# A change to a kernel

A Trainium2 kernel in raw Bass. Each change is traced through the code before it is run; then its result is given, and at the end why.

## The inputs

From the reference program:

~~~python
kernel_name = 'mk_seq_postln_d1_jaxref_r4_78abd4'
~~~

The reference program's inputs, by name, type and shape:

~~~text
L0_attn_x: float32 [8, 1024, 256]
L0_attn_c_attn_w: float32 [768, 256]
L0_attn_c_attn_b: float32 [768]
L0_attn_q2l_w: float32 [32, 16]
L0_attn_q2l_b: float32 [32]
L0_attn_kv2l_w: float32 [32, 16]
L0_attn_kv2l_b: float32 [32]
L0_attn_l2o_w: float32 [16, 32]
L0_attn_l2o_b: float32 [16]
L0_attn_wqk_w: float32 [32, 32]
L0_attn_wqk_b: float32 [32]
L0_attn_cproj_w: float32 [256, 256]
L0_attn_cproj_b: float32 [256]
L0_ffn_gate_w: float32 [256, 8]
L0_ffn_w1: float32 [8, 256, 512]
L0_ffn_b1: float32 [8, 512]
L0_ffn_ln1_g: float32 [8, 512]
L0_ffn_ln1_b: float32 [8, 512]
L0_ffn_w2: float32 [8, 512, 256]
L0_ffn_b2: float32 [8, 256]
L0_ffn_ln_g: float32 [256]
L0_ffn_ln_b: float32 [256]
~~~

## The kernel

This version passes the check below. Parts that the changes do not touch are left out, as marked.

~~~python
from contextlib import ExitStack
import numpy as np
import concourse.bass as bass
from concourse import mybir
F32, F32R, BF16 = mybir.dt.float32, mybir.dt.float32r, mybir.dt.bfloat16
I32, U32 = mybir.dt.int32, mybir.dt.uint32
ACT = mybir.ActivationFunctionType
ALU = mybir.AluOpType
AX_X = mybir.AxisListType.X
P = 128
B, T, C = 8, 1024, 256
NH, HD, L = 16, 16, 32
HG = P // L
GROUPS = NH // HG
KC = C // P
TB = T // P
HALF = 512
E, H = 8, 512
FC = H // P
# ... lines 20 to 25 left out
BF16_BITS = ("mask", "before", "ones")
# ... lines 27 to 30 left out
UNITS = GROUPS * B
VW = HD + 1
def weight_phase(nc, dram, wts, consts, lat_dram, token_of_row, xs):
    with ExitStack() as ctx:
        sb = lambda name, shape, dt=F32: ctx.enter_context(nc.sbuf_tensor(name, shape, dt))
        sem = lambda name: ctx.enter_context(nc.semaphore(name))
# ... lines 37 to 41 left out
        lat_b = sb("lat_b", [P, 2])
        bv_rep = sb("bv_rep", [P, 2, P])
        kvb_rep = sb("kvb_rep", [P, 2, P])
        lo_b = sb("lo_b", [P, 1])
        wqk_raw = sb("wqk_raw", [P, P])
        qb_raw = sb("qb_raw", [P, 1])
        cproj_b = sb("cproj_b", [P, C])
        vo_m = sb("vo_m", [P, P])
        vo_b = sb("vo_b", [P, 2, P])
        lat_hi = sb("lat_hi", [P, KC, 2, NH * L], F32R)
        lat_lo = sb("lat_lo", [P, KC, 2, NH * L], F32R)
        lat_ps = [ctx.enter_context(nc.psum_tensor(f"lat_ps{i}", [P, HALF], F32)) for i in range(4)]
        vo_ps = [ctx.enter_context(nc.psum_tensor(f"vo_ps{i}", [P, HALF], F32)) for i in range(2)]
        m_ps = ctx.enter_context(nc.psum_tensor("m_ps", [P, HALF], F32))
        b_ps = ctx.enter_context(nc.psum_tensor("b_ps", [P, HALF], F32))
        x_raw = [xs["raw"], sb("x_raw1", [P, T])]
        x_loaded, x_split, tables_loaded = sem("x0_loaded"), sem("x0_split"), sem("tables_loaded")
        loaded, products_done, m_copied = sem("w_loaded"), sem("products_done"), sem("m_copied")
        lat_split, vo_hi_ready, split = sem("lat_split"), sem("vo_hi_ready"), sem("w_split")
        vo_b_ready, lat_kept = sem("vo_b_ready"), sem("lat_kept")
        block = ctx.enter_context(nc.Block())
        loads = [(wn, "w_nat"), (bd_lat, "bd_lat"), (kv_bd, "kv_bd"), (lo_bd, "lo_bd"), (b_cols, "b_cols"),
# ... lines 64 to 70 stand in the diff
                sp.dma_start(dst[:], dram[name]).then_inc(loaded, 16)
            for kc in range(KC):
                sp.dma_start(x_raw[kc][:], dram["xT"][0, P * kc:P * kc + P, :]).then_inc(x_loaded, 16)
            for dst, name in tables:
                sp.dma_start(dst[:], dram[name]).then_inc(tables_loaded, 16)
            sp.dma_start(token_of_row.rearrange("(p s) o -> p s o", p=P), dram["no_token"]).then_inc(tables_loaded, 16)
            sp.wait_ge(lat_split, 2 * KC)
            for g in range(GROUPS):
                sp.dma_start(lat_dram[g, :, :, :, 0, :],
                             lat_hi[:, :, :, P * g:P * g + P].bitcast(F32)).then_inc(lat_kept, 16)
            sp.wait_ge(lat_kept, 16 * 2 * GROUPS)
            sp.wait_ge(tables_loaded, 16 * len(tables) + 16)
        @block.scalar
        def _(act):
            act.wait_ge(lat_split, 4 * KC)
            for g in range(GROUPS):
                act.dma_start(lat_dram[g, :, :, :, 1, :],
                              lat_lo[:, :, :, P * g:P * g + P].bitcast(F32)).then_inc(lat_kept, 16)
            act.wait_ge(lat_kept, 16 * 2 * GROUPS)
        @block.tensor
        def _(pe):
            pe.wait_ge(loaded, 16 * len(loads))
# ... lines 93 to 112 left out
            for i in range(2):
                cols = slice(2 * P + P * i, 2 * P + P * i + P)
                nc.tensor.matmul(b_ps[:, cols], vo_m[:], bv_rep[:, i, :], start=True, stop=False)
                nc.tensor.matmul(b_ps[:, cols], lo_bd[:, 0, :], kvb_rep[:, 0, :], start=False, stop=False)
                last = nc.tensor.matmul(b_ps[:, cols], lo_bd[:, 1, :], kvb_rep[:, 1, :], start=False, stop=True)
# ... lines 118 to 144 left out
            dve.wait_ge(vo_hi_ready, KC)
            for kc in range(KC):
                nc.vector.tensor_tensor(wts["vo_lo"][:, kc, :], vo_ps[kc][:, 0:C],
                                        wts["vo_hi"][:, kc, :].bitcast(F32), ALU.subtract)
            dve.wait_ge(x_loaded, 16 * KC)
            for kc in range(KC):
                nc.vector.tensor_copy(xs["hi"][:, kc, :], x_raw[kc][:]).then_inc(x_split, 1)
            for kc in range(KC):
                dve.wait_ge(x_split, kc + 1)
                nc.vector.tensor_tensor(xs["lo"][:, kc, :], x_raw[kc][:], xs["hi"][:, kc, :].bitcast(F32),
                                        ALU.subtract).then_inc(x_split, 1)
            for side in range(2):
                nc.vector.tensor_scalar(wts["lat_bias"][:, side, :], b_ps[:, GROUPS * side:GROUPS * side + GROUPS],
                                        lat_b[:, side:side + 1], None, ALU.add)
            dve.wait_ge(products_done, 2 * KC + 3)
            nc.vector.tensor_tensor(wts["z_bias"][:], m_ps[:, 0:C], cproj_b[:], ALU.add).then_inc(split, 1)
            dve.wait_ge(split, 1)
            dve.wait_ge(x_split, 2 * KC)
PLACES = {
    "LAT": (-53.5, 0), "Uq": (-50.25, 0.875), "SWAPq": (-49.25, 0), "ROPEq": (-45, 0), "WQ": (-41.5, 1.625),
    "QL": (-41, 1.125), "STACKq": (-32.25, 0.875), "Uk": (-43.75, 0.625), "SWAPk": (-43, 0), "ROPEk": (-37.25, 0.5),
    "KH": (-34.75, 1.75), "KL": (-33.75, 1.875), "STACKk": (-29.75, 6.375), "S": (-27.75, 22.375), "MT": (-4.5, 0),
    "MD": (-3.25, 0), "PV": (5.25, 2), "OE": (11.5, 15.625), "PACK": (24.75, 0), "RCP": (28.75, 0), "INV": (31.25, 0),
    "Y": (36.5, 0), "X": (-60.75, 2.5), "V": (-23.5, 1.5), "RES": (4.5, 0), "ZB": (10.75, 0), "C": (39.5, 1),
    "NORM": (43.5, 0), "NX": (49.25, 0.75), "ZT": (53.5, 1.5), "G": (54.5, 1.5), "STORE": (68.25, 0),
    "R": (66.5, 0.375), "E": (72, 0), "CNT": (72.25, 0.375), "SCAT": (77, 3.5)}
def attention_phase(nc, dram, wts, consts, xs, lat_dram, inv_dram, x1_dram, token_of_row, routes, tail, attention,
                    ffn):
    with ExitStack() as ctx:
        sb = lambda name, shape, dt=F32: attention.enter_context(nc.sbuf_tensor(name, shape, dt))
        sem = lambda name: ctx.enter_context(nc.semaphore(name))
        lat_w = sb("lat_w", [P, KC, 2, 2, P], F32R)
        x_raw, x_hi, x_lo = xs["raw"], xs["hi"], xs["lo"]
        u = [sb(f"u{s}", [P, T]) for s in range(2)]
        u_rot = [sb(f"u_rot{s}", [P, T]) for s in range(2)]
        hi = u_rot
        q_stack = [sb("q_stack_a", [3 * L + 2, 2, HG, HALF], F32R), sb("q_stack_b", [3 * L + 2, 3, HG, HALF], F32R)]
        k_stack = sb("k_stack", [3 * L + 2, 2, HG, T], F32R)
        v_ones = sb("v_ones", [P, 2, TB, NH, VW])
        probs = sb("probs", [P, 2, HG, 2 * HALF])
        neg_part = sb("neg_part", [P, 2, HG * TB // 2])
        neg_max = sb("neg_max", [P, 2, HG * TB])
        max_hi = sb("max_hi", [HG * TB, P], F32R)
        max_lo = sb("max_lo", [HG * TB, P], F32R)
        o_sb, sums, inv, inv_rep, y_T = (tail[k] for k in ("o_sb", "sums", "inv", "inv_rep", "y_T"))
        z, z_T, z_stats, z_mv, z_ve, z_rstd = (tail[k] for k in ("z", "z_T", "z_stats", "z_mv", "z_ve", "z_rstd"))
        half, logits, rank, base = (tail[k] for k in ("half", "logits", "rank", "base"))
        before, ones, chosen, first, second = (tail[k] for k in ("before", "ones", "chosen", "first", "second"))
        top, best, slot_f, slot, ids_f, ids = (tail[k] for k in ("top", "best", "slot_f", "slot", "ids_f", "ids"))
        gap, gap_exp, gap_sum = (tail[k] for k in ("gap", "gap_exp", "gap_sum"))
        weight = ids.bitcast(F32)[:, :, :, 2]
        flat = lambda m: m.rearrange("p t e -> p (t e)")
        over_tiles = lambda m: m.unsqueeze(2).to_broadcast([P, TB, E])
        over_experts = lambda m: m[:].unsqueeze(1).to_broadcast([P, TB, E])
        ring = [ctx.enter_context(nc.psum_tensor(f"ring{i}", [P, HALF], F32)) for i in range(4)]
        sc = [attention.enter_context(nc.psum_tensor(f"scores_T{i}", [P, HALF], F32)) for i in range(3)]
        o_ps = attention.enter_context(nc.psum_tensor("o_ps", [P, HALF], F32))
        x_loaded, x_hi_ready, x_lo_ready = sem("x_loaded"), sem("x_hi_ready"), sem("x_lo_ready")
        lat_loaded, res_loaded = sem("lat_loaded"), sem("res_loaded")
        ring_full = sem("ring_full")
        u_ready = [sem("u_ready_q"), sem("u_ready_k")]
        rot_loaded = [sem("rot_q"), sem("rot_k")]
        cos_done, sin_done = [sem("cos_q"), sem("cos_k")], [sem("sin_q"), sem("sin_k")]
        rope_done = [sem("rope_q_done"), sem("rope_k_done")]
        q_hi_ready, q_lo_ready = sem("q_hi_ready"), sem("q_lo_ready")
        k_hi_ready, k_lo_ready = sem("k_hi_ready"), sem("k_lo_ready")
        stacked = [[sem("stacked_qa"), sem("stacked_qb")], [sem("stacked_ka"), sem("stacked_kb")]]
# ... lines 212 to 217 stand in the diff
        z_biased, z_ready, stats_ready, mv_ready = sem("z_biased"), sem("z_ready"), sem("stats_ready"), sem("mv_ready")
        ve_ready, rstd_ready, x1_ready, x1_stored = sem("ve_ready"), sem("rstd_ready"), sem("x1_ready"), sem("x1_stored")
        z_T_ready, logits_ready, tables = sem("z_T_ready"), sem("logits_ready"), sem("tables")
        routed, chosen_set, scattered = sem("routed"), sem("chosen_set"), sem("scattered")
        gap_exp_ready = sem("gap_exp_ready")
        def step_blocks(s):
            c, pair = STEPS[s]
            blocks = [(kb, max(HALF * c, P * kb), HALF * (c + 1) - max(HALF * c, P * kb)) for kb in pair]
            return c, [(kb, q0, w, slice(HALF - w, HALF) if j == 0 else slice(HALF, HALF + w))
                       for j, (kb, q0, w) in enumerate(blocks)]
        row_parts = [(h, qb, 0) for qb in range(TB) for h in range(HG)]
        row_parts += [(h, qb, 1) for qb in range(4, TB) for h in range(HG)]
        s_place = {it: i for i, it in enumerate(row_parts)}
        s_cost = [150 + min(HALF, P * (qb + 1) - HALF * part) for _, qb, part in row_parts]
        s_share = [sum(s_cost[:i]) / sum(s_cost) for i in range(len(row_parts))]
        row_buf = lambda n, part: n % (2, 3)[part]
        diag_place = {(s, h): HG * i + h for i, s in enumerate(DIAG_STEPS) for h in range(HG)}
        def unit_items(n):
            b, g = n // GROUPS, n % GROUPS
            at = [(HG * s + h, ("B", n, s, h)) for s in range(6) for h in range(HG)]
            def put(name, *items):
                first, pace = PLACES[name]
                at.extend((first + pace * i, it) for i, it in enumerate(items))
            put("LAT", ("LAT", n))
            for side, letter in enumerate("qk"):
                put("U" + letter, ("U", n, side, 0), ("U", n, side, 1))
                put("SWAP" + letter, ("SWAP", n, side))
                put("ROPE" + letter, *[("ROPE", n, side, *x) for x in ((0, 0), (0, 1), (1, 0), (0, 2), (1, 1), (1, 2))])
                put("STACK" + letter, ("STACK", n, side, 0), ("STACK", n, side, 1))
            put("WQ", ("WQ", n, 0), ("WQ", n, 1))
            put("QL", ("QL", n, 0), ("QL", n, 1))
            put("KH", ("KH", n, 0), ("KH", n, 1))
            put("KL", ("KL", n, 0), ("KL", n, 1))
            first, width = PLACES["S"]
            at += [(first + width * s_share[i], ("S", n) + it) for i, it in enumerate(row_parts)]
            put("MT", ("MT", n))
            put("MD", ("MD", n))
# ... lines 255 to 260 stand in the diff
                put("Y", ("Y", n))
            if g == 0 and b:
                put("X", *[("X", b, kc) for kc in range(KC)])
            if g == 0:
                put("V", *[("V", b, i) for i in range(TB // 2)])
            if g == 2:
                put("RES", ("RES", b))
                put("ZB", ("ZB", b))
            if g == GROUPS - 1:
                for name in ("C", "NX", "G"):
                    put(name, *[(name, b, tb) for tb in range(TB)])
                first, pace = PLACES["ZT"]
                ahead = 1 if b == B - 1 else 0
                at += [(first - ahead + pace * tb, ("ZT", b, tb)) for tb in range(TB)]
                put("NORM", ("NORM", b))
                put("STORE", ("STORE", b))
                put("R", *[("R", b, i) for i in range(R_STEPS)])
                put("E", ("E", b))
                put("CNT", ("CNT", b))
                put("SCAT", *[("SCAT", b, k, tb) for k in range(2) for tb in range(TB)])
            if n == 0:
                at.append((-25, ("TABLES", 0)))
            return [(24 * n + place, it) for place, it in at]
        def is_late(it):
            return (it[0] == "Y" and it[1] == UNITS - 1
                    or it[0] in ("C", "NORM", "NX", "ZT", "G", "STORE", "R", "E", "CNT", "SCAT") and it[1] == B - 1)
        R_STEPS, R_CHOSEN, R_GAP, R_COUNTED = 25, 12, 13, 15
        items = [it for _, it in sorted((p for n in range(UNITS) for p in unit_items(n)), key=lambda p: p[0])]
        main, late = [it for it in items if not is_late(it)], [it for it in items if is_late(it)]
        items = main + late
        RING = ("S", "U", "WQ", "MT", "C", "ZT", "G", "V", "CNT")
        ring_place = {it: i for i, it in enumerate(it for it in items if it[0] in RING)}
        def freed(it):
# ... lines 294 to 304 left out
            if kind == "CNT":
# ... lines 306 to 309 left out
        def sync_items(sp, items):
            for it in items:
# ... lines 312 to 326 left out
                    s = it[2]
                    sp.wait_ge(u_ready[s], 2 * n + 2)
                    sp.dma_start(u_rot[s][0:P // 2, :], u[s][P // 2:P, :]).then_inc(rot_loaded[s], 16)
                    sp.dma_start(u_rot[s][P // 2:P, :], u[s][0:P // 2, :]).then_inc(rot_loaded[s], 16)
                elif kind == "STACK":
                    side, part = it[2:]
                    cols = slice(HALF * part, HALF * part + HALF)
                    sp.wait_ge((q_lo_ready, k_lo_ready)[side], 2 * n + part + 1)
                    held = n - (3 if side == 0 and part == 1 else 2)
                    if held >= 0:
                        sp.wait_ge(sc_full, 48 * held + ((16, 48), (32, 48))[side][part])
                    dst = q_stack[part][:, row_buf(n, part)] if side == 0 else k_stack[:, n % 2, :, cols]
                    for i, src in enumerate(((hi[0], hi[0], u[0]), (hi[1], u[1], hi[1]))[side]):
                        sp.dma_start(dst[i:3 * L:3].bitcast(F32), src[:, cols]).then_inc(stacked[side][part], 16)
                elif kind == "MD":
                    for i, (src, signal) in enumerate(((max_hi, max_hi_ready), (max_lo, max_lo_ready))):
                        sp.wait_ge(signal, n + 1)
                        for part in range(2):
                            sp.dma_start(q_stack[part][3 * L + i:3 * L + i + 1, row_buf(n, part)].bitcast(F32),
                                         src[HALF // P * HG * part:HALF // P * HG * (part + 1), :].bitcast(F32)
                                         ).then_inc(max_row, 16)
                elif kind == "PACK":
# ... lines 349 to 360 stand in the diff
                    if n >= 2:
                        sp.wait_ge(y_ready, n // 2)
                    row = P // 2 * (n % 2)
                    sp.dma_start(inv_rep[row:row + P // 2, :],
                                 inv_dram[n].unsqueeze(1).to_broadcast([HG, HD, T])).then_inc(inv_spread, 16)
                elif kind == "RES":
                    if n:
                        sp.wait_ge(x1_stored, 16 * n)
                        sp.wait_ge(logits_ready, TB * n)
                    sp.dma_start(z[:], dram["x"][n].rearrange("(tb p) c -> p tb c", p=P)).then_inc(res_loaded, 16)
                elif kind == "STORE":
                    sp.wait_ge(x1_ready, TB * n + TB)
                    sp.dma_start(x1_dram[n].rearrange("(tb p) c -> p tb c", p=P), z[:]).then_inc(x1_stored, 16)
        def tensor_items(pe, items):
            for it in items:
                kind, n = it[:2]
                if kind in RING:
                    place = ring_place[it]
                    out = ring[place % 4]
                    if place >= 4:
                        pe.wait_ge(*freed(ring_users[place - 4]))
                if kind == "B":
                    s, h = it[2:]
                    t = 2 * (24 * n + HG * s + h)
                    if s == 0 and h == 0:
                        pe.wait_ge(max_row, 64 * n + 64)
                        if n == 0:
                            pe.wait_ge(consts_set, 3)
                    c, blocks = step_blocks(s)
                    for j, (kb, q0, w, cols) in enumerate(blocks):
                        if t + j >= 3:
                            pe.wait_ge(exp_done, t + j - 2)
# ... lines 393 to 398 stand in the diff
                    c, blocks = step_blocks(s)
                    kb, q0, w, cols = blocks[j]
                    if j == 0 and s in DIAG_STEPS:
                        pe.wait_ge(kept, 16 * n + diag_place[s, HG - 1] + 1)
                    elif j == 0:
                        pe.wait_ge(exp_done, 2 * (24 * n + HG * s + HG))
                    if s == 0 and g == 0 and j == 0:
                        pe.wait_ge(v_ready, TB // 2 * (b + 1))
                    if s in (0, 2) and j == 0 and 2 * n + c:
                        pe.wait_ge(o_moved, 2 * n + c)
                    for h in range(HG):
                        last = nc.tensor.matmul(o_ps[32 * h:32 * h + VW, q0 - HALF * c:HALF],
                                                v_ones[:, b % 2, kb, HG * g + h, :], probs[:, s % 2, h, cols],
                                                start=kb == 0, stop=kb == 4 * c + 3)
                    last.then_inc(pv_done, 1)
                elif kind == "V":
                    if it[2] == 0 and n:
                        pe.wait_ge(x_lo_ready, KC * n)
                    for j in range(2):
                        t = slice(P * (2 * it[2] + j), P * (2 * it[2] + j) + P)
                        terms = [(a, w_, kc) for kc in range(KC) for a, w_ in
                                 ((x_hi, wts["vo_hi"]), (x_hi, wts["vo_lo"]), (x_lo, wts["vo_hi"]))]
# ... lines 421 to 424 left out
                elif kind == "U":
# ... lines 426 to 430 left out
                    cols = slice(HALF * part, HALF * part + HALF)
                    terms = [(w_, a, kc) for kc in range(KC) for w_, a in ((0, x_hi), (0, x_lo), (1, x_hi))]
                    for i, (w_, a, kc) in enumerate(terms):
                        last = nc.tensor.matmul(out[:], lat_w[:, kc, side, w_, :], a[:, kc, cols],
                                                start=i == 0, stop=i == 5)
                    last.then_inc(ring_full, 1)
                elif kind == "WQ":
                    part = it[2]
                    pe.wait_ge(rope_done[0], 2 * n + part + 1)
                    nc.tensor.matmul(out[:], wts["wqk"][:], u[0][:, HALF * part:HALF * part + HALF],
                                     start=True, stop=True).then_inc(ring_full, 1)
                elif kind == "S":
# ... lines 443 to 450 left out
                    k0, k1 = HALF * part, min(HALF * part + HALF, P * (qb + 1))
                    nc.tensor.matmul(out[:, 0:k1 - k0], q_stack[qb // 4][0:3 * L, row_buf(n, qb // 4), h, P * (qb % 4):P * (qb % 4) + P],
                                     k_stack[0:3 * L, n % 2, h, k0:k1], start=True, stop=True).then_inc(ring_full, 1)
                elif kind == "MT":
                    pe.wait_ge(max_taken, 48 * n + 48)
                    nc.tensor.transpose(out[0:HG * TB, 0:P], neg_max[:, n % 2, :],
                                        consts["ident"][:]).then_inc(ring_full, 1)
                elif kind == "C":
                    tb = it[2]
                    if tb == 0:
                        pe.wait_ge(y_ready, 2 * n + 2)
# ... lines 462 to 465 left out
                elif kind == "ZT":
                    tb = it[2]
                    pe.wait_ge(x1_ready, TB * n + tb + 1)
                    for kc in range(KC):
                        last = nc.tensor.transpose(out[:, P * kc:P * kc + P], z[:, tb, P * kc:P * kc + P],
                                                   consts["ident"][:])
# ... lines 472 to 479 left out
                elif kind == "CNT":
# ... lines 481 to 489 left out
        def scalar_items(act, items):
            for it in items:
# ... lines 492 to 495 left out
                if kind == "B":
                    s, h = it[2:]
                    t = 2 * (24 * n + HG * s + h)
                    if h == 0 and 6 * n + s >= 2:
                        act.wait_ge(pv_done, 2 * (6 * n + s - 1))
                    for j, (_, _, w, cols) in enumerate(step_blocks(s)[1]):
                        act.wait_ge(sc_full, t + j + 1)
                        nc.scalar.activation(probs[:, s % 2, h, cols], sc[(t + j) % 3][:, HALF - w:HALF],
                                             ACT.Exp).then_inc(exp_done, 1)
                elif kind == "U":
# ... lines 506 to 510 left out
                    nc.scalar.activation(u[side][:, HALF * part:HALF * part + HALF], src[:], ACT.Identity,
                                         bias=wts["lat_bias"][:, side, n % GROUPS:n % GROUPS + 1]
                                         ).then_inc(u_ready[side], 1)
                elif kind == "WQ":
                    cols = slice(HALF * it[2], HALF * it[2] + HALF)
                    act.wait_ge(ring_full, place + 1)
                    nc.scalar.activation(hi[0][:, cols].bitcast(F32R), src[:], ACT.Identity,
                                         bias=wts["q_bias"][:, 0:1]).then_inc(q_hi_ready, 1)
                elif kind == "KH":
                    cols = slice(HALF * it[2], HALF * it[2] + HALF)
                    act.wait_ge(rope_done[1], 2 * n + it[2] + 1)
                    nc.scalar.activation(hi[1][:, cols].bitcast(F32R), u[1][:, cols],
                                         ACT.Identity).then_inc(k_hi_ready, 1)
                elif kind == "MT":
# ... lines 525 to 527 left out
                    nc.scalar.activation(max_hi[:], src[0:HG * TB, 0:P], ACT.Identity).then_inc(max_hi_ready, 1)
                elif kind == "OE":
                    c = it[2]
                    act.wait_ge(pv_done, 12 * n + (4, 12)[c])
                    if c == 0 and n:
                        act.wait_ge(packed, 64 * n)
                        act.wait_ge(sums_loaded, 16 * n)
                    if n == 0 and c == 0:
                        act.wait_ge(consts_set, 3)
                    nc.scalar.activation(o_sb[:, HALF * c:HALF * c + HALF], o_ps[:], ACT.Identity).then_inc(o_moved, 1)
                elif kind == "V":
# ... lines 539 to 542 left out
                    nc.scalar.activation(v_ones[:, n % 2, 2 * i:2 * i + 2, :, 0:HD],
# ... lines 544 to 563 left out
        def route_step(b, i):
# ... lines 565 to 588 left out
            counts = ring[ring_place["CNT", b] % 4]
# ... lines 590 to 610 left out
            if i == 23:
                return nc.vector.reciprocal(weight[:, 0, :], gap_sum[:])
            return nc.vector.tensor_tensor(weight[:, 1, :], weight[:, 0, :], gap_exp[:], ALU.mult)
        def vector_items(dve, items):
            for it in items:
# ... lines 616 to 631 left out
                elif kind == "QL":
                    part = it[2]
                    cols = slice(HALF * part, HALF * part + HALF)
                    src = ring[ring_place["WQ", n, part] % 4]
                    dve.wait_ge(q_hi_ready, 2 * n + part + 1)
                    nc.vector.scalar_tensor_tensor(out=u[0][:, cols].bitcast(F32R), in0=src[:],
                                                   scalar=wts["q_bias"][:, 0:1], in1=hi[0][:, cols],
                                                   op0=ALU.add, op1=ALU.subtract).then_inc(q_lo_ready, 1)
                elif kind == "KL":
                    part = it[2]
                    cols = slice(HALF * part, HALF * part + HALF)
                    dve.wait_ge(k_hi_ready, 2 * n + part + 1)
                    nc.vector.tensor_tensor(u[1][:, cols].bitcast(F32R), u[1][:, cols], hi[1][:, cols],
                                            ALU.subtract).then_inc(k_lo_ready, 1)
                elif kind == "S":
                    h, qb, part = it[2:]
                    w = min(HALF, P * (qb + 1) - HALF * part)
                    col = slice(16 * (qb // 4) + 4 * h + qb % 4, 16 * (qb // 4) + 4 * h + qb % 4 + 1)
                    part_col = slice(4 * h + qb % 4, 4 * h + qb % 4 + 1)
                    dve.wait_ge(ring_full, place + 1)
                    if qb >= 4 and part == 0:
                        nc.vector.tensor_reduce(neg_part[:, n % 2, part_col], src[:], AX_X, ALU.max,
                                                negate=True).then_inc(max_taken, 1)
                    else:
                        if part == 1:
                            dve.wait_ge(max_taken, 48 * n + s_place[h, qb, 0] + 1)
                        nc.vector.tensor_tensor_reduce(
                            out=src[:, 0:w], in0=src[:, 0:w], in1=consts["mask"][:, HALF - w:HALF], scale=-1.0,
                            scalar=neg_part[:, n % 2, part_col] if part else -NEG, op0=ALU.add, op1=ALU.min,
                            accum_out=neg_max[:, n % 2, col]).then_inc(max_taken, 1)
                elif kind == "MT":
# ... lines 663 to 669 stand in the diff
                    nc.vector.reciprocal(inv[:], sums[:]).then_inc(inv_ready, 1)
                elif kind == "C":
                    tb = it[2]
                    done = TB * n + tb + 1
                    dve.wait_ge(ring_full, place + 1)
                    if tb == 0:
                        dve.wait_ge(z_biased, n + 1)
                    nc.vector.tensor_tensor(z[:, tb, :], src[:, 0:C], z[:, tb, :], ALU.add).then_inc(z_ready, 1)
                    dve.wait_ge(z_ready, done)
                    nc.vector.bn_stats(z_stats[:, tb, :], z[:, tb, :]).then_inc(stats_ready, 1)
                    dve.wait_ge(stats_ready, done)
                    nc.vector.bn_aggr(z_mv[:, tb, :], z_stats[:, tb, :]).then_inc(mv_ready, 1)
                elif kind == "NX":
                    tb = it[2]
                    if tb == 0:
                        dve.wait_ge(rstd_ready, n + 1)
                    nc.vector.tensor_scalar(z[:, tb, :], z[:, tb, :], z_mv[:, tb, 0:1], z_rstd[:, tb:tb + 1],
                                            ALU.subtract, ALU.mult).then_inc(x1_ready, 1)
                elif kind == "G":
                    tb = it[2]
                    dve.wait_ge(ring_full, place + 1)
                    if tb == 0 and n:
                        dve.wait_ge(routed, R_STEPS * n)
                    nc.vector.tensor_copy(logits[:, tb, :], src[:, 0:E]).then_inc(logits_ready, 1)
                elif kind == "R":
# ... lines 695 to 703 left out
                    if i == 13:
                        dve.wait_ge(ring_full, ring_place["CNT", n] + 1)
# ... lines 706 to 716 left out
        def rope_step(engine, ops, n, s, part, op):
            cols = slice(HALF * part, HALF * part + HALF)
            done = 2 * n + part + 1
            if op == 0:
                engine.wait_ge(rot_loaded[s], 32 * n + 32)
                ops.tensor_tensor(u[s][:, cols], u[s][:, cols], consts["cos"][:, cols],
                                  ALU.mult).then_inc(cos_done[s], 1)
            elif op == 1:
                ops.tensor_tensor(u_rot[s][:, cols], u_rot[s][:, cols], consts["sin"][:, cols],
                                  ALU.mult).then_inc(sin_done[s], 1)
            else:
                engine.wait_ge(cos_done[s], done)
                engine.wait_ge(sin_done[s], done)
                ops.tensor_tensor(u[s][:, cols], u[s][:, cols], u_rot[s][:, cols],
                                  ALU.add).then_inc(rope_done[s], 1)
        def gpsimd_items(pool, items, zero):
            for it in items:
# ... lines 734 to 737 left out
                elif kind == "B":
                    s, h = it[2:]
                    if s in DIAG_STEPS:
                        w = step_blocks(s)[1][0][2]
                        pool.wait_ge(exp_done, 2 * (24 * n + HG * s + h + 1))
                        both = probs[:, s % 2, h, HALF - w:HALF + w].rearrange("p (j q) -> p j q", j=2)[:, :, 0:P]
                        nc.gpsimd.affine_select(both, both, [[0, 2], [1, P]], ALU.is_ge, zero, base=0,
                                                channel_multiplier=-1).then_inc(kept, 1)
                elif kind == "Y":
                    pool.wait_ge(inv_spread, 16 * n + 16)
                    pool.wait_ge(packed, 64 * n + 64)
                    pair = n % GROUPS // 2
                    nc.gpsimd.tensor_tensor(y_T[:, pair, :], y_T[:, pair, :], inv_rep[:], ALU.mult).then_inc(y_ready, 1)
# ... lines 751 to 765 left out
                elif kind == "SCAT":
# ... lines 767 to 798 left out
        sb = lambda name, shape, dt=F32: scratch.enter_context(nc.sbuf_tensor(name, shape, dt))
# ... lines 800 to 823 left out
        norm_at, scat_at = late.index(("NORM", B - 1)), late.index(("SCAT", B - 1, 0, 0))
# ... lines 825 to 898 left out
    sb = lambda name, shape, dt=F32: ctx.enter_context(nc.sbuf_tensor(name, shape, dt))
# ... lines 900 to 904 left out
def expert_phase(nc, experts, routes, tail, x1_rows, token_of_row, y_rows):
    with ExitStack() as ctx:
        sb = lambda name, shape, dt=F32: ctx.enter_context(nc.sbuf_tensor(name, shape, dt))
        sem = lambda name: ctx.enter_context(nc.semaphore(name))
# ... lines 909 to 916 left out
        g = [tail["o_sb"][:, H * a:H * a + H].rearrange("p (f t) -> p f t", f=FC) for a in range(2)]
# ... lines 918 to 920 left out
        ps = lambda name: [ctx.enter_context(nc.psum_tensor(f"{name}{a}", [P, HALF], F32)) for a in range(2)]
# ... lines 922 to 932 left out
        y_full, y_ready, half_set = sem("y_full"), sem("y_ready"), sem("e_half_set")
        block = ctx.enter_context(nc.Block())
        tile = lambda k: 0 <= k < MAX_TILES
        pairs = [slice(0, 2), slice(2, 4)]
        @block.gpsimd
        def _(pool):
            pool.wait_ge(half_set, 1)
            for k in range(-6, MAX_TILES + 2):
# ... lines 941 to 953 left out
                if tile(k - 2):
                    j = k - 2
                    pool.wait_ge(y_ready, j + 1)
# ... lines 957 to 972 left out
        def _(pe):
            def expert(j):
                return pe.value_load(routes["expert"][0:1, j:j + 1], min_val=0, max_val=E - 1)
            for k in range(-4, MAX_TILES + 1):
                if tile(k):
# ... lines 978 to 980 left out
                    for f in range(FC):
                        last = nc.tensor.transpose(ht_ps[k % 2][:, P * f:P * f + P], h_norm[k % 3][:, P * f:P * f + P],
                                                   routes["ident"][:])
                    last.then_inc(ht_full, 1)
                if tile(k - 1):
                    j = k - 1
                    e = expert(j)
                    if j >= 2:
                        pe.wait_ge(y_ready, j - 1)
# ... lines 990 to 998 left out
                if tile(k + 4):
# ... lines 1000 to 1003 left out
                    for kc in range(KC):
                        last = nc.tensor.transpose(xt_ps[j % 2][:, P * kc:P * kc + P], x_in[j % 4][:, P * kc:P * kc + P],
                                                   routes["ident"][:])
# ... lines 1007 to 1021 left out
        def _(act):
            for k in range(-4, MAX_TILES + 1):
# ... lines 1024 to 1037 left out
                if tile(k - 1):
# ... lines 1039 to 1043 left out
                    nc.scalar.activation(y_out[j % 4], y_ps[j % 2][:, 0:C], ACT.Identity,
                                         scale=tok[:, j % 16, 2:3].bitcast(F32)).then_inc(y_ready, 1)
# ... lines 1046 to 1092 left out
def combine_phase(nc, dram, routes, x1_rows, y_rows, out):
    with ExitStack() as ctx:
        sb = lambda name, shape, dt=F32: ctx.enter_context(nc.sbuf_tensor(name, shape, dt))
        sem = lambda name: ctx.enter_context(nc.semaphore(name))
# ... lines 1097 to 1110 left out
        banks = lambda name: [[ctx.enter_context(nc.psum_tensor(f"{name}{a}_{i}", [P, HALF], F32)) for i in range(CG // 2)]
# ... lines 1112 to 1149 left out
        def _(pe):
            for n in range(n_groups):
                if n < n_groups:
# ... lines 1153 to 1155 left out
                    for t in range(CG):
                        nc.tensor.matmul(f(n, t), routes["ident"][:], x1[n % AHEAD][:, t, :], start=True, stop=False)
                        pe.wait_ge(summed, CG * n + t + 1)
                        nc.tensor.matmul(f(n, t), routes["ident"][:], y[0][n % AHEAD][:, t, :], start=False,
# ... lines 1160 to 1163 left out
                if n < n_groups:
                    if n >= 2:
                        pe.wait_ge(v_done, CG * (n - 1))
                    for t in range(CG):
                        nc.tensor.matmul(xb(n, t), routes["ident"][:], x1[n % AHEAD][:, t, :], start=True, stop=False)
                        nc.tensor.matmul(xb(n, t), pick[:], b_rows[:], start=False, stop=True).then_inc(xb_ready, 1)
        @block.vector
        def _(dve):
# ... lines 1172 to 1186 left out
            def invert(i, n):
                d = n % 2
                dve.wait_ge(sd_done[i], n + 1)
                nc.vector.reciprocal(guess[:, i, :], sd[:, i, d, :]).then_inc(guessed[i], 1)
# ... lines 1191 to 1276 left out
                        act.wait_ge(stored[d], 16 * (m // 2))
                    for t in range(CG):
                        nc.scalar.activation(o[d][:, t, :], v[d][:, t, :], ACT.Identity,
                                             bias=nmr[:, 1, d, t:t + 1],
                                             scale=rstd[:, 1, d, t:t + 1]).then_inc(out_ready, 1)
def tail_buffers(ctx, nc):
    sb = lambda name, shape, dt=F32: ctx.enter_context(nc.sbuf_tensor(name, shape, dt))
    return {"o_sb": sb("o_sb", [P, T]), "sums": sb("sums", [P, L]), "inv": sb("inv", [P, L]),
            "inv_rep": sb("inv_rep", [P, T]), "y_T": sb("y_T", [P, 2, T]), "z": sb("z", [P, TB, C]),
            "z_T": sb("z_T", [P, C]), "z_stats": sb("z_stats", [P, TB, 6]), "z_mv": sb("z_mv", [P, TB, 2]),
            "z_ve": sb("z_ve", [P, TB]), "z_rstd": sb("z_rstd", [P, TB]), "half": sb("a_minus_half", [P, TB]),
            "logits": sb("logits", [P, TB, E]), "rank": sb("rank", [P, E]), "base": sb("base", [P, E]),
            "before": sb("before", [P, P], BF16), "ones": sb("ones_bf", [P, P], BF16),
            "chosen": sb("chosen", [P, TB + 1, E], BF16), "first": sb("first", [P, TB, E]),
            "second": sb("second", [P, TB, E]), "top": sb("top", [P, 2, TB]), "best": sb("best", [P, TB]),
            "slot_f": sb("slot_f", [P, 2, TB]), "ids_f": sb("ids_f", [P, 2, TB, 2]),
            "slot": sb("slot", [P, 2, TB], I32), "ids": sb("ids", [P, 2, TB, 3], I32),
            "gap": sb("gap", [P, TB]), "gap_exp": sb("gap_exp", [P, TB]), "gap_sum": sb("gap_sum", [P, TB]),
            "cproj": sb("cproj_w", [P, KC, C]), "z_bias": sb("z_bias", [P, C]),
            "gate": sb("gate_w", [P, KC, E])}
def attention_weights(ctx, nc, routes, tail):
    sb = lambda name, shape, dt=F32: ctx.enter_context(nc.sbuf_tensor(name, shape, dt))
    wts = {"lat_bias": sb("lat_bias", [P, 2, GROUPS]), "vo_hi": sb("vo_hi", [P, KC, C], F32R),
# ... lines 1300 to 1306 stand in the diff
    dram = {k: ap.bitcast(BF16) if k in BF16_BITS else ap for k, ap in dram.items()}
    x1 = nc.dram_tensor("x1", (B, T, C), F32).ap()
    token_of_row = nc.dram_tensor("token_of_row", (ROWS, 3), I32).ap()
    y_rows = nc.dram_tensor("y_rows", (2 * B * T + ROWS, C), F32).ap()
    lat = nc.dram_tensor("lat_split", (GROUPS, P, KC, 2, 2, P), F32).ap()
    inv = nc.dram_tensor("inv_sums", (UNITS, HG, T), F32).ap()
    with ExitStack() as ctx:
        sb = lambda name, shape, dt=F32: ctx.enter_context(nc.sbuf_tensor(name, shape, dt))
        routes = {"ident": sb("ident", [P, P])}
        tail = tail_buffers(ctx, nc)
        with ExitStack() as ffn, ExitStack() as attention:
            wts, consts, xs = attention_weights(attention, nc, routes, tail)
            weight_phase(nc, dram, wts, consts, lat, token_of_row, xs)
            experts = attention_phase(nc, dram, wts, consts, xs, lat, inv, x1, token_of_row, routes, tail, attention,
                                      ffn)
            expert_phase(nc, experts, routes, tail, x1.rearrange("b t c -> (b t) c"), token_of_row, y_rows)
        combine_phase(nc, dram, routes, x1.rearrange("b t c -> (b t) c"), y_rows, out.rearrange("b t c -> (b t) c"))
def ffn_layouts(a):
    w1, w2 = a["L0_ffn_w1"], a["L0_ffn_w2"]
    p = np.arange(P)
    cols = lambda m: m.reshape(E, FC, P).transpose(2, 1, 0)
    return {
        "gate": a["L0_ffn_gate_w"].reshape(KC, P, E).transpose(1, 0, 2),
        "w1": w1.reshape(E, KC, P, H).transpose(2, 0, 1, 3).reshape(P, E, KC * H),
        "w2": w2.reshape(E, FC, P, C).transpose(2, 0, 1, 3).reshape(P, E, FC * C), "b1": a["L0_ffn_b1"], "b2": a["L0_ffn_b2"],
        "ln1_g": cols(a["L0_ffn_ln1_g"]), "ln1_b": cols(a["L0_ffn_ln1_b"]),
        "ln_g": np.repeat(a["L0_ffn_ln_g"][None], P, 0), "ln_b": np.repeat(a["L0_ffn_ln_b"][None], P, 0),
        "rank": np.repeat(np.arange(E, 0, -1, dtype=np.float32)[None], P, 0),
        "limit": np.repeat(P * np.arange(TILES, dtype=np.float32)[None], P, 0),
        "slot_no": np.repeat(np.arange(MAX_TILES, dtype=np.float32)[None], P, 0),
        "tile_row": np.repeat(P * np.arange(MAX_TILES, dtype=np.float32)[None], P, 0),
        "ids_f": (P * np.arange(TB)[None, None, :, None] + p[:, None, None, None]
                  + B * T * np.arange(2)[None, :, None, None] * np.arange(2)[None, None, None]).astype(np.float32),
        "base": np.repeat(CAP * np.arange(E, dtype=np.float32)[None], P, 0),
        "no_token": np.stack([np.zeros(ROWS), 2 * B * T + np.arange(ROWS), np.zeros(ROWS)],
                             1).astype(np.int32).reshape(P, ROWS // P, 3),
        "before": bf16_bits(p[:, None] < p[None]),
        "ones": bf16_bits(np.ones((P, P))), "rows2": np.repeat((p[:, None] < 2).astype(np.float32), P, 1),
    }
def latent_rows():
    p = np.arange(P)
    return 2 * (p % (P // 2) // HG) + p // (P // 2), p % HG
def rope_tables():
    inv = (np.float32(1.0) / np.float32(10000.0) ** (np.arange(0, L, 2, dtype=np.float32) / np.float32(L)))
    freq = np.outer(np.arange(T, dtype=np.float32), inv.astype(np.float32)).astype(np.float32)
    cos = np.repeat(np.cos(freq), 2, axis=1).T
    sin = np.repeat(np.sin(freq), 2, axis=1).T * np.tile(np.array([-1, 1], np.float32), L // 2)[:, None]
    latent, _ = latent_rows()
    return cos[latent].astype(np.float32), sin[latent].astype(np.float32)
def block_diag(a, n):
    out = np.zeros((n * a.shape[0], n * a.shape[1]), a.dtype)
    for i in range(n):
        out[i * a.shape[0]:(i + 1) * a.shape[0], i * a.shape[1]:(i + 1) * a.shape[1]] = a
    return out
def bf16_bits(a):
    return (np.ascontiguousarray(a, dtype=np.float32).view(np.uint32) >> 16).astype(np.uint16)
def layouts(i):
    a = {k: np.asarray(v) for k, v in i.items()}
    rows = lambda m: np.ascontiguousarray(m.reshape(-1, P, m.shape[-1]).transpose(1, 0, 2))
    q2l, kv2l, l2o = a["L0_attn_q2l_w"], a["L0_attn_kv2l_w"], a["L0_attn_l2o_w"]
    latent, head = latent_rows()
    unit_cols = np.concatenate([L * (HG * u + head) + latent for u in range(2)])
    bq = a["L0_attn_c_attn_b"].reshape(6, P)
    wqk = a["L0_attn_wqk_w"]
# ... lines 1371 to 1376 stand in the diff
        "w_nat": rows(a["L0_attn_c_attn_w"]),
        "bd_lat": np.stack([block_diag(q2l.T, 8)[:, unit_cols], block_diag(kv2l.T, 8)[:, unit_cols]], 1),
        "kv_bd": rows(block_diag(kv2l, 8)), "lo_bd": rows(block_diag(l2o.T, 8)),
        "b_cols": np.ascontiguousarray(bq.T),
        "lat_b": np.stack([a["L0_attn_q2l_b"][latent], a["L0_attn_kv2l_b"][latent]], 1),
        "bv_rep": np.ascontiguousarray(np.repeat(bq[4:6].T[:, :, None], P, 2)),
        "kvb_rep": rows(np.repeat(np.tile(a["L0_attn_kv2l_b"], 8)[:, None], P, 1)),
        "lo_b": np.tile(a["L0_attn_l2o_b"], 8)[:, None],
# ... lines 1385 to 1391 stand in the diff
def kernel(**inputs):
    import concourse.bacc as bacc
    from concourse.bass_utils import run_bass_kernel_spmd
    nc = bacc.Bacc("TRN2", target_bir_lowering=False, num_devices=1)
    arrays = layouts(inputs)
    dram = {k: nc.dram_tensor("in_" + k, v.shape, mybir.dt.from_np(v.dtype), kind="ExternalInput").ap()
            for k, v in arrays.items()}
    out = nc.dram_tensor("out", (B, T, C), F32, kind="ExternalOutput").ap()
    build(nc, dram, out)
    r = run_bass_kernel_spmd(nc, [{"in_" + k: v for k, v in arrays.items()}], core_ids=[0])
    return r.results[0]["out"]
~~~

## The check

Each version is built for the chip and then run in the instruction-level simulator with its race detector on. The run must end, and the outputs must be finite and agree with the reference within bounds. A version can fail by a data race, a semaphore race, a deadlock, NaN or inf, wrong values, a read of memory that it has not written, or a refusal by the build. The simulator fills memory that was never written with NaN and refuses most reads of bytes that still belong to an earlier tile. The race detector takes semaphore waits and drains, with what follows from them, as order. Queue order serves between TensorE's matmuls and transposes, except in the row-tile case below; on another engine it does not order a compute instruction's write after an earlier compute instruction's read, whatever the distance. It also counts as data races, when nothing orders them, two engines on one PSUM bank and 32-partition quadrant, reads included; two matmuls from different row tiles of one tiling mode into one bank and quadrant; and two Pool instructions in which different Q7 cores both read or both write the same 16 partitions, the cores being counted from each operand's start partition. A wait on an engine's compute instruction covers its earlier compute instructions. Most reads of SBUF or PSUM bytes last written under another tensor's name are refused, padding included.

## Change 1, to the kernel above

~~~diff
--- before.py
+++ after.py
@@ -64,7 +64,7 @@
                  (lat_b, "lat_b"), (bv_rep, "bv_rep"), (kvb_rep, "kvb_rep"), (lo_b, "lo_b"),
                  (wqk_raw, "wqk_bd"), (qb_raw, "wqk_b"), (wts["cproj"], "cproj"), (cproj_b, "cproj_b")]
         tables = [(wts["gate"], "gate"), (consts["cos"], "cos"), (consts["sin"], "sin"),
-                  (consts["ident"], "ident"), (consts["mask"], "mask")]
+                  (consts["ident"], "ident"), (consts["mask"], "mask"), (consts["sums_of"], "sums_of")]
         @block.sync
         def _(sp):
             for dst, name in loads:
@@ -212,6 +212,7 @@
         consts_set, half_set, v_ready = sem("consts_set"), sem("a_half_set"), sem("v_ready")
         max_taken, max_hi_ready, max_lo_ready, max_row = (sem("max_taken"), sem("max_hi_ready"), sem("max_lo_ready"),
                                                           sem("max_row"))
+        sums_copied = sem("sums_copied")
         sc_full, exp_done, kept, pv_done = sem("sc_full"), sem("exp_done"), sem("kept"), sem("pv_done")
         o_moved, packed, sums_loaded, inv_ready = sem("o_moved"), sem("packed"), sem("sums_loaded"), sem("inv_ready")
         inv_kept, inv_spread, y_ready = sem("inv_kept"), sem("inv_spread"), sem("y_ready")
@@ -255,6 +256,8 @@
             put("PV", *[("PV", n, s, j) for s in range(6) for j in range(2)])
             put("OE", ("OE", n, 0), ("OE", n, 1))
             put("PACK", ("PACK", n))
+            if n == UNITS - 1:
+                put("PACK", ("SUMS", n))
             put("RCP", ("RCP", n))
             put("INV", ("INV", n))
             if n % 2:
@@ -349,12 +352,13 @@
                     sp.wait_ge(o_moved, 2 * n + 2)
                     if n % 4 == 0 and n >= 4:
                         sp.wait_ge(z_ready, TB * (n // GROUPS))
-                    sp.dma_start(sums[:], o_sb[HD:P:32, :]).then_inc(sums_loaded, 16)
+                    if n < UNITS - 1:
+                        sp.dma_start(sums[:], o_sb[HD:P:32, :]).then_inc(sums_loaded, 16)
                     for h in range(HG):
                         row = P // 2 * (n % 2) + HD * h
                         sp.dma_start(y_T[row:row + HD, n % GROUPS // 2, :],
                                      o_sb[32 * h:32 * h + HD, :]).then_inc(packed, 16)
-                elif kind == "INV":
+                elif kind == "INV" and n < UNITS - 1:
                     sp.wait_ge(inv_ready, n + 1)
                     sp.dma_start(inv_dram[n].rearrange("h (j i) -> (h j) i", i=L), inv[:]).then_inc(inv_kept, 16)
                     sp.wait_ge(inv_kept, 16 * n + 16)
@@ -393,6 +397,12 @@
                         nc.tensor.matmul(sc[(t + j) % 3][:, HALF - w:HALF], k_stack[:, n % 2, h, P * kb:P * kb + P],
                                          q_stack[c][:, row_buf(n, c), h, q0 - HALF * c:q0 - HALF * c + w],
                                          start=True, stop=True).then_inc(sc_full, 1)
+                elif kind == "SUMS":
+                    pe.wait_ge(exp_done, 48 * UNITS)
+                    for part in range(2):
+                        pe.wait_ge(o_moved, 2 * n + part + 1)
+                        nc.tensor.matmul(sc[part][:, :], consts["sums_of"][:], o_sb[:, HALF * part:HALF * part + HALF],
+                                         start=True, stop=True).then_inc(sums_copied, 1)
                 elif kind == "PV":
                     s, j = it[2:]
                     b, g = n // GROUPS, n % GROUPS
@@ -663,7 +673,13 @@
                     dve.wait_ge(max_hi_ready, n + 1)
                     nc.vector.tensor_tensor(max_lo[:], src[0:HG * TB, 0:P], max_hi[:].bitcast(F32),
                                             ALU.subtract).then_inc(max_lo_ready, 1)
-                elif kind == "RCP":
+                elif kind == "SUMS":
+                    dve.wait_ge(y_ready, n // 2)
+                    for part in range(2):
+                        cols = slice(HALF * part, HALF * part + HALF)
+                        dve.wait_ge(sums_copied, part + 1)
+                        nc.vector.reciprocal(inv_rep[P // 2:P, cols], sc[part][P // 2:P, :]).then_inc(inv_spread, 8)
+                elif kind == "RCP" and n < UNITS - 1:
                     dve.wait_ge(sums_loaded, 16 * n + 16)
                     if n:
                         dve.wait_ge(inv_kept, 16 * n)
@@ -1300,7 +1316,7 @@
            "vo_lo": sb("vo_lo", [P, KC, C], F32R), "wqk": sb("wqk", [P, P]), "q_bias": sb("q_bias", [P, 1]),
            "cproj": tail["cproj"], "z_bias": tail["z_bias"], "gate": tail["gate"]}
     consts = {"cos": sb("cos", [P, T]), "sin": sb("sin", [P, T]), "ident": routes["ident"],
-              "mask": sb("mask", [P, HALF], BF16)}
+              "mask": sb("mask", [P, HALF], BF16), "sums_of": sb("sums_of", [P, P])}
     xs = {"raw": sb("x_raw", [P, T]), "hi": sb("x_hi", [P, KC, T], F32R), "lo": sb("x_lo", [P, KC, T], F32R)}
     return wts, consts, xs
 def build(nc, dram, out):
@@ -1371,6 +1387,9 @@
     same = head[:, None] == head[None, :]
     cos, sin = rope_tables()
     keep = np.arange(P)[:, None] >= np.arange(P)[None, :]
+    sums_of = np.zeros((P, P), np.float32)
+    for h in range(HG):
+        sums_of[32 * h + HD, P // 2 + HD * h:P // 2 + HD * h + HD] = 1.0
     mask = np.concatenate([np.zeros((P, HALF - P), np.float32), np.where(keep, 0.0, NEG)], 1)
     d = {
         "x": a["L0_attn_x"], "xT": np.ascontiguousarray(a["L0_attn_x"].transpose(0, 2, 1)),
@@ -1385,7 +1404,7 @@
         "wqk_bd": np.where(same, wqk[latent[None, :], latent[:, None]], np.float32(0)),
         "wqk_b": a["L0_attn_wqk_b"][latent][:, None],
         "cproj": rows(a["L0_attn_cproj_w"].T), "cproj_b": np.repeat(a["L0_attn_cproj_b"][None], P, 0),
-        "cos": cos, "sin": sin, "ident": np.eye(P, dtype=np.float32), "mask": bf16_bits(mask),
+        "cos": cos, "sin": sin, "ident": np.eye(P, dtype=np.float32), "mask": bf16_bits(mask), "sums_of": sums_of,
     }
     d.update(ffn_layouts(a))
     return {k: np.ascontiguousarray(v) for k, v in d.items()}
~~~

### Trace

1. The hunks in order.
 - `tables` gains `(consts["sums_of"], "sums_of")`, one more DMA on `tables_loaded`.
 - `sums_copied` is a new semaphore.
 - `unit_items` adds `("SUMS", n)` for n = 31, at the place of `"PACK"`.
 - `sync_items`: `PACK` skips the `sums` DMA for n = 31, and `INV` is skipped for n = 31.
 - `tensor_items` gains `SUMS`: two matmuls of `sums_of` with `o_sb` into `sc[0]` and `sc[1]`, with waits on `exp_done` and `o_moved`, incrementing `sums_copied`.
 - `vector_items` gains `SUMS`: two reciprocals of `sc[part][64:128]` into `inv_rep[64:128]`, each adding 8 to `inv_spread`. `RCP` is skipped for n = 31.
 - `sums_of` is a new [128, 128] F32 SBUF tensor, with its host array and its entry in `d`.

2. Load of `sums_of`. The wait is `sp.wait_ge(tables_loaded, 16 * len(tables) + 16)`: with six tables it is 112, against 6 DMAs plus the `token_of_row` DMA, 7 × 16 = 112. The count follows the list, and the sync engine waits inside the weight phase block before attention begins. The tensor is written under its own name, all 128 rows and columns. It costs 512 bytes per partition; the full SBUF total cannot be formed from the printed lines, so no sum is taken.

3. Values of the new matmul. `sums_of[32*h + 16, 64 + 16*h : 64 + 16*h + 16] = 1`, so out[64 + 16h + d, q] = o_sb[32h + 16, q]. The old path broadcast `inv_dram[n]` as [HG, HD, T] onto rows 64.. for odd n, giving the same row 64 + 16h + d. The layouts agree, as does the `row = P // 2 * (n % 2) + HD * h` of `y_T`. Rows 32h+17 to 32h+31 of `o_sb` enter with weight zero. Are they finite? `nc.scalar.activation(o_sb[...], o_ps[:], ...)` copies all 128 rows, and its `consts_set` wait points at an initialisation, but the lines that set `o_ps` are left out. The point stays unsettled.

4. Legality. PE takes two F32 SBUF operands, K = 128, M = 128, N = 512, one full 2 KiB PSUM bank, the limit the Trainium skill gives. The reciprocal reads one PSUM input at partition 64 and writes SBUF at partition 64. Both fit. The increment of 8 on a compute instruction is unusual: the Trainium skill states 1 for compute semaphores, and whether 8 is refused cannot be read from the code.

5. Reuse of `sc`. Does a late exp still read a bank? Each unit has 24 (s, h) pairs with two blocks each, 48 exps, so `pe.wait_ge(exp_done, 48 * UNITS)` = 1536 covers every exp of all 32 units. The last B of unit 31 stands at 744 + 23 = 767, ahead of SUMS at 744 + 24.75 = 768.75, so PE has issued all score matmuls by then. That wait can be met, and closes bank conflicts on `sc`.

6. `inv_spread` accounting. `Y` for n = 31 waits 16·31 + 16 = 512. DMAs give 16 for units 0 to 30, 496, and the two reciprocals give 16, so all are needed. Could the eights meet the earlier wait of `Y` 29 at 480? DVE first does `dve.wait_ge(y_ready, n // 2)` = 15, and Y of 1, 3, ..., 29 is 15 instructions, so Y 29 is over. The same line orders the overwrite of `inv_rep[64:128]` after Y 29's read. The DMA of unit 30 writes rows 0 to 63, disjoint.

7. Skipped items. For n = 31 no `sums_loaded` increment arises; the consumer `act.wait_ge(sums_loaded, 16 * n)` in OE of 31 wants 496, supplied by units 0 to 30. `RCP` 31 would have wanted 512 and is skipped. `INV` 31 would have wanted `inv_ready` 32 and is skipped. These waits leave together with their producers.

8. Place of SUMS on PE. `"PACK": (24.75, 0)` was on the sync queue, where waiting early for `o_moved` holds up only later DMAs. Now an item at that place stands on PE too. What follows it there? `"PV": (5.25, 2)` with twelve items: i = 0 at 5.25, i = 6 at 17.25, i = 9 at 23.25, i = 10 at 25.25, i = 11 at 27.25. For n = 31, PV (31, 5, 0) stands at 769.25 and PV (31, 5, 1) at 771.25. SUMS stands at 768.75, before both. `items` is sorted by place, `is_late` names neither SUMS nor PV, so both are in `main` in that order, and `tensor_items` does `for it in items:`.

9. Waits of SUMS by hand.
 - Part 0: `pe.wait_ge(o_moved, 2 * n + part + 1)` = 63. It needs OE (31, 0), which wants `pv_done` 12·31 + 4 = 376. The first four PV items, at 749.25 to 755.25, give it, so part 0 runs.
 - Part 1: `o_moved` 64, which needs OE (31, 1). That is `act.wait_ge(pv_done, 12 * n + (4, 12)[c])` = 384.
 - Before SUMS PE has issued PV 0 to 9 of unit 31, so `pv_done` reaches 372 + 10 = 382. The missing two increments come from PV 10 and 11, which PE reaches only after SUMS.

10. Can anything else raise `o_moved` to 64 or `pv_done` to 384? `o_moved` has only the `.then_inc(o_moved, 1)` of OE, two per unit, 64 in all at the very last. `pv_done` has only `last.then_inc(pv_done, 1)` of PV, twelve per unit. Neither has another printed producer. PE issues waits in program order, so a blocked wait holds the later PV matmuls. The finding is a cycle: PE SUMS part 1 waits for OE (31, 1), which waits for PV (31, 5, 0) and (31, 5, 1), which stand behind SUMS on PE.

11. Could the omitted calls reorder PE's list? Lines 767 to 898, where the lists are handed over, are partly left out; `late.index` there deals with the late list, and `ring_place` is tied to the order of `items`, which argues for PE following `main` as sorted. An unseen line is not relied on.

12. Weighing. Values, bank reuse and semaphore counts hold up where they can be followed; the 8 increment and SBUF growth are minor unknowns at build. The cycle on PE needs no particular timing and arises on every schedule in the last unit. The forecast is a hang: PE stuck at `o_moved` 64 with `pv_done` at 382.

Verdict before the run: it deadlocks (chance of passing: 4 in 100).

### Result

The version deadlocked.

~~~text
DeadlockException: Deadlock detected!
simulate(): machine quiescent with 41 timeline(s) still parked — deadlock:
  Core 0: ACT waits for PE, PE waits for ACT.
  Core 0: ACT is stuck at I-16584 (Activation, kernel.py:547): p
~~~

## Trying a fix

Step 9 found this. Line 547 is the activation of OE (31, 1), so ACT parks on `pv_done` 384 while PE, at 382, parks on `o_moved` 64. The message is cut after "p". SUMS must follow PV (31, 5, 1) on PE; RCP's place does that.

~~~diff
--- before.py
+++ after.py
@@ -258,5 +258,5 @@
             put("PACK", ("PACK", n))
             if n == UNITS - 1:
-                put("PACK", ("SUMS", n))
+                put("RCP", ("SUMS", n))
             put("RCP", ("RCP", n))
             put("INV", ("INV", n))
~~~

SUMS moves from 768.75 to 772.75, behind the last PV at 771.25, so PE can raise `pv_done` to 384 first. It stays in `main`, while `sc` and `sums_of` are still allocated, and no count changes. What remains open is whatever the deadlock hid: the increment by 8, finite values in the unused rows of `o_sb`, or a left-out wait on `inv_kept`. A pass is more likely than not. Chance of passing: 80 in 100.

The patched version passed the check.

The run confirms that SUMS at 772.75 lets unit 31 finish, and that no second fault fails the check; the patched version was not run on a chip. The patch cures the fault and keeps the whole change. `"INV"`, at 775.25, would serve as well by its place. The remark before that run that `sc` and `sums_of` are still allocated during `main` likely holds, but rests on left-out lines.

## Why change 1 failed

The rule comes from the code: a wait stands in front of the later instructions of its own engine. The Trainium skill says MATMULs start in program order, so a chip would hang too (not run).

`PACK` itself was safe at 24.75: its printed handler runs on the sync queue, which issues no PV, and in unit 31 no DMA that PV or OE needs stands behind its wait.

The trace in hindsight. The forecast was right: step 8 decided it with the places, and steps 9 and 10 closed the cycle; a recount agrees. Step 11 rightly left the hand-over of the lists, which is in left-out lines, unused; the reported PE and ACT wait agrees with the sorted order. The doubts about the increment of 8 in step 4, the unweighted rows of `o_sb` in step 3 and the unsummed SBUF growth in step 2 are settled for the check: the patched version keeps all three and passes.

To carry over. When work that waits moves to another engine, check that every instruction of that engine that its waits need, directly or through other engines, stands earlier in that engine's own order.
